# A change to a kernel

A Trainium2 kernel in raw Bass. Each change is traced through the code before it is run; then its result is given, and at the end why.

## The kernel

This version passes the check below. Parts that the changes do not touch are left out, as marked.

~~~python
import numpy as np
import concourse.bass as bass
from concourse import mybir
from contextlib import ExitStack
NB = 128
T = 64
D = 128
NG = 16
H = 16
class Queues:
    def __init__(self, nc, ctx):
        self.nc, self.ctx = nc, ctx
        self.sems, self.count = {}, {}
        self.lists = {e: [] for e in ("pe", "act", "dve", "pool", "sp")}
    def add(self, eng, fn, waits=(), sig=None, inc=1):
        done = None
        if sig is not None:
            if sig not in self.sems:
                self.sems[sig] = self.ctx.enter_context(self.nc.semaphore("s_" + sig))
                self.count[sig] = 0
            self.count[sig] += inc
            done = (sig, self.count[sig])
        self.lists[eng].append((fn, tuple(w for w in waits if w is not None), sig, inc))
        return done
    def emit(self, eng, e):
        seen = {}
        for fn, waits, sig, inc in self.lists[eng]:
            need = {}
            for name, value in waits:
                need[name] = max(need.get(name, 0), value)
            for name, value in need.items():
# ... lines 32 to 38 left out
    def __init__(self, banks):
        self.banks, self.freed, self.n = banks, [()] * len(banks), 0
    def get(self):
        i = self.n % len(self.banks)
        self.n += 1
        return i, self.banks[i], self.freed[i]
    def free(self, i, *reads):
        self.freed[i] = reads
def decoder_kernel(nc, a, out):
    F32, F16, BF = mybir.dt.float32, mybir.dt.float16, mybir.dt.bfloat16
    ALU, ACT, AX = mybir.AluOpType, mybir.ActivationFunctionType, mybir.AxisListType
    SM = 8.0 ** -0.5
    with ExitStack() as ctx:
        q = Queues(nc, ctx)
        add = q.add
        def sb(name, cols, dt=F32, parts=128):
            return ctx.enter_context(nc.sbuf_tensor(name, [parts, cols], dt))
        banks = [ctx.enter_context(nc.psum_tensor(f"bank{i}", [128, 512], F32)) for i in range(8)]
        PS = Banks(banks)
        held = {}
        def load(name, dt=F32, t=None):
            shape = a[name].shape
            if t is None:
                t = sb("w_" + name, shape[1], dt, shape[0])
            add("sp", lambda e, t=t, n=name: e.dma_start(t[:, :], a[n]), sig="weights", inc=16)
            held[name] = t
            return t
        two = range(2)
        Qblk, PT, kp = [sb(f"Qblk{i}", 8192, F16) for i in two], [sb(f"PT{i}", 1024) for i in two], sb("kp", 2048)
        late = [Qblk[n][:, 2048 * i:2048 * i + 2048].bitcast(F32) for n in two for i in range(4)]
        WqT, WkT, WvT, Wpj = [load(n, t=late[i]) for i, n in enumerate(("WqT", "WkT", "WvT", "Wpj"))]
        Wfc, Wpr = load("Wfc", t=late[4][:, 0:512]), load("Wpr", t=late[4][:, 512:1024])
        lnb = load("lnbrep", t=late[5][:, 0:512])
# ... lines 72 to 79 left out
        lnw, ident, ones2, jm = load("lnw"), load("ident"), load("ones2"), load("jm")
        place = {k: load("place_" + k, F16) for k in ("qh", "ql", "kh", "kl")}
        tmask, jmask2 = load("tmask"), load("jmask2")
        sel = sb("sel", 2048, BF)
        n_w = len(held)
        weights = ("weights", 16 * n_w)
        ones = sb("ones", 128)
        mhalf = sb("mhalf", 4)
        o1 = add("dve", lambda e: e.memset(ones[:, :], 1.0), sig="const")
        o2 = add("dve", lambda e: e.memset(mhalf[:, :], -0.5), sig="const")
        Wqf, Wkf, Mh = sb("Wqf", 512), sb("Wkf", 512), sb("Mh", 2048)
        onesb, qbias = sb("onesb", 128, BF), sb("qbias", 512, BF)
        nbeta, biasA, bias2, bias3 = sb("nbeta", 512), sb("biasA", 128), sb("bias2", 128), sb("bias3", 128)
        tfc, Aw = sb("tfc", 512, F16), sb("Aw", 512)
        o3 = add("dve", lambda e: e.memset(onesb[:, :], 1.0), sig="const")
        o4 = add("dve", lambda e: e.memset(qbias[:, :], 0.0), sig="const")
        def prep():
            def pe(fns, waits, sig="w_pe"):
                for f in fns[:-1]:
                    add("pe", f, waits)
                    waits = ()
                return add("pe", fns[-1], waits, sig=sig)
            ready = [add("dve", lambda e: e.tensor_copy(sel[:, :], selw[:, :]), [weights], sig="w_dve")]
            for W, f, dst in ((WqT, fq, Wqf), (WkT, fk, Wkf)):
                i, bk, fr = PS.get()
                m = pe([lambda e, W=W, f=f, bk=bk, c=c: e.matmul(bk[:, c * 64:c * 64 + 64], W[:, c * 128:c * 128 + 128], f[:, :], start=True, stop=True)
                        for c in range(8)], [weights, *fr])
                r = add("act", lambda e, bk=bk, dst=dst: e.activation(dst[:, :], bk[:, :], ACT.Copy), [m], sig="w_act")
                PS.free(i, r)
                ready.append(r)
            i, bk, fr = PS.get()
            fns = []
            for c in range(8):
                o = bk[0:1, c * 64:c * 64 + 64]
                fns.append(lambda e, o=o, c=c: e.matmul(o, bqT[:, c:c + 1], fq[:, :], start=True, stop=False))
                fns.append(lambda e, o=o, c=c: e.matmul(o, bkT[:, c:c + 1], fk[:, :], start=False, stop=True))
            m = pe(fns, fr)
            rest = [bk[0:1, :], brow[0], brow[1]]
            r = o4
            for n in range(3):
                o = qbias[32 * n:32 * n + 1, :]
                r = add("dve", lambda e, n=n, o=o: e.tensor_copy(o, rest[n]), [m, r], sig="w_dve")
                if n < 2:
                    r = add("dve", lambda e, n=n, o=o: e.tensor_copy(brow[2], o), [r], sig="w_dve")
                    r = add("dve", lambda e, n=n, o=o: e.tensor_tensor(rest[n + 1], rest[n], brow[2], ALU.subtract), [r], sig="w_dve")
            PS.free(i, r)
            ready.append(r)
# ... lines 127 to 139 left out
            def acc(lhs, rhs, row, n):
                fns = [lambda e, c=c, bk=bk: e.matmul(bk[:, 0:128], lhs[:, c * 128:c * 128 + 128], rhs[:, c * 128:c * 128 + 128],
                                                      start=(c == 0), stop=(c == n - 1 and row is None)) for c in range(n)]
                if row is not None:
                    fns.append(lambda e, bk=bk: e.matmul(bk[:, 0:128], ones[0:1, 0:128], row[0:1, :], start=False, stop=True))
                return fns
# ... lines 146 to 159 left out
            for n, W in enumerate((Wfc, Wpr)):
                c = add("dve", lambda e, n=n, W=W: e.tensor_reduce(colsum[:, n:n + 1], W[:, :], AX.X, ALU.add, apply_absolute_value=True),
                        [weights], sig="w_dve")
            i, bk, fr = PS.get()
            m = pe([lambda e, bk=bk: e.matmul(bk[:, 0:2], ones[:, :], colsum[:, :], start=True, stop=True)], [c, *fr])
            h1 = add("dve", lambda e, bk=bk: e.tensor_scalar(hg[:, 0:2], bk[:, 0:2], 1.0 / 65536, 1e-6, ALU.mult, ALU.add), [m], sig="w_dve")
            PS.free(i, h1)
            h2 = add("dve", lambda e: e.tensor_scalar(hg[:, 2:4], hg[:, 0:2], -0.5, None, ALU.mult), [h1], sig="w_dve")
            h3 = add("dve", lambda e: e.tensor_scalar(hg[:, 0:2], hg[:, 0:2], 0.5, None, ALU.mult), [h2], sig="w_dve")
            for n, (W, dst) in enumerate(((Wfc, tfc), (Wpr, tpr))):
                t1 = add("dve", lambda e, n=n, W=W: e.tensor_scalar(tmp[:, :], W[:, :], hg[:, 2 + n:3 + n], None, ALU.is_lt), [h3], sig="w_dve")
                h3 = add("dve", lambda e, n=n, W=W, dst=dst: e.scalar_tensor_tensor(dst[:, :], W[:, :], hg[:, n:n + 1], tmp[:, :], ALU.is_gt, ALU.subtract),
                         [t1], sig="w_dve")
            for c in range(4):
                h4 = add("dve", lambda e, c=c: e.tensor_scalar(Aw[:, c * 128:c * 128 + 128], tpr[:, c * 128:c * 128 + 128], lnw[:, c:c + 1], None, ALU.mult),
                         [h3], sig="w_dve")
            ready.append(h4)
            i, bk, fr = PS.get()
            m = pe(acc(lnb, tpr, None, 4), [h3, *fr])
            r = add("act", lambda e, bk=bk: e.activation(bias3[:, :], bk[:, 0:128], ACT.Copy), [m], sig="w_act")
            PS.free(i, r)
            ready.append(r)
            return ready
        prepared = [o3, *prep()]
        xs, xT, cxT = [sb(f"xs{i}", 512) for i in two], [sb(f"xT{i}", 512) for i in two], [sb(f"cxT{i}", 512) for i in two]
        qn, prod, qT = [sb(f"qn{i}", 512) for i in two], sb("prod", 512), sb("qT", 2048)
        dsum, Dv, DT, xb = sb("dsum", 64), sb("Dv", 128), sb("DT", 128), sb("xb", 512)
        GT, Cb = [sb(f"GT{i}", 512) for i in range(3)], [sb(f"Cb{i}", 512) for i in range(4)]
        x1, x1b, x1T = [sb(f"x1{i}", 512) for i in two], [sb(f"x1b{i}", 512) for i in range(3)], sb("x1T", 512)
        Qh, Ql = [sb(f"Qh{i}", 512, F16) for i in two], [sb(f"Ql{i}", 512, F16) for i in two]
        Qs, Ks = [sb(f"Qs{i}", 512, F16) for i in two], [sb(f"Ks{i}", 2048, F16) for i in two]
        Vblk = [sb(f"Vblk{i}", 2048) for i in two]
        mx, Mrow = [sb(f"mx{i}", 64) for i in two], sb("Mrow", 256, BF)
        OT = [sb(f"OT{i}", 256) for i in two]
        rs, cn, cT = [sb(f"rs{i}", 32, F32, 64) for i in two], [sb(f"cn{i}", 256, F32, 64) for i in two], [sb(f"cT{i}", 128) for i in two]
        x2, x2b = [sb(f"x2{i}", 512) for i in two], [sb(f"x2b{i}", 512) for i in two]
        x2h, x2l = sb("x2h", 512, F16), sb("x2l", 512, F16)
        g, gT = [sb(f"g{i}", 512) for i in range(4)], [sb(f"gT{i}", 512) for i in two]
        yo = [sb(f"yo{i}", 512) for i in two]
        stats = {k: (sb("st" + k, 24), sb("mv" + k, 8), sb("ve" + k, 4), sb("rstd" + k, 4)) for k in "1234"}
        V4 = [v[:, :].rearrange("p (n c) -> p n c", c=32) for v in Vblk]
        vset = None
        for n in two:
            vset = add("pool", lambda e, n=n: e.memset(Vblk[n][:, :], 0.0), [vset], sig="const_pool")
            vset = add("pool", lambda e, n=n: e.memset(V4[n][0:64, :, 8:9], 1.0), [vset], sig="const_pool")
            vset = add("pool", lambda e, n=n: e.memset(V4[n][64:128, :, 17:18], 1.0), [vset], sig="const_pool")
        vset = add("pool", lambda e: e.memset(Mrow[64:128, :], 0.0), [vset], sig="const_pool")
        vset = add("pool", lambda e: e.memset(Dv[:, :], 0.0), [vset], sig="const_pool")
        last = {(k, n): prepared for k in ("Qblk", "PT") for n in two}
        got = {}
        def loads_x(s):
            p = s % 2
            got["xs", s] = add("sp", lambda e: e.dma_start(xs[p][:, :], a["x_nat"][s]), last.get(("xs", p), ()), sig=f"dma_xs{p}", inc=16)
            got["xT", s] = add("sp", lambda e: e.dma_start(xT[p][:, :], a["xT"][s]), last.get(("xT", p), ()), sig=f"dma_xT{p}", inc=16)
        def loads_c(s):
            p = s % 2
            got["cxT", s] = add("sp", lambda e: e.dma_start(cxT[p][:, :], a["cxT"][s]), last.get(("cxT", p), ()), sig=f"dma_cx{p}", inc=16)
        def layernorm(k, x, summed, eps=1e-5):
            st, mv, ve, rstd = stats[k]
            for t in range(4):
                b = add("dve", lambda e, t=t: e.bn_stats(st[:, 6 * t:6 * t + 6], x[:, t * 128:t * 128 + 128]), [summed[t], *last.get(("st", k), ())], sig="ln_st" + k)
            for t in range(4):
                m = add("dve", lambda e, t=t: e.bn_aggr(mv[:, 2 * t:2 * t + 2], st[:, 6 * t:6 * t + 6]), [b, *last.get(("st", k), ())], sig="ln_mv" + k)
            v = add("pool", lambda e: e.tensor_scalar(ve[:, :], mv[:, 1::2], eps, 1.0, ALU.add, ALU.mult), [m], sig="ln_ve" + k)
            r = add("pool", lambda e: e.tensor_tensor(rstd[:, :], ve[:, :], mhalf[:, :], ALU.pow), [v, o2], sig="ln_r" + k)
            done = []
            for t in range(4):
                done.append(add("dve", lambda e, t=t: e.tensor_scalar(
                    x[:, t * 128:t * 128 + 128], x[:, t * 128:t * 128 + 128], mv[:, 2 * t:2 * t + 1], rstd[:, t:t + 1], ALU.subtract, ALU.mult),
                    [r, m], sig="ln_x" + k))
            last["st", k] = (done[-1],)
            return done
        def stage_a(s):
            p = s % 2
            h = {}
            ch = []
            def kexp(t):
                i, bk, fr = PS.get()
                m = add("pe", lambda e: e.matmul(bk[:, :], xT[p][:, t * 128:t * 128 + 128], Wkf[:, :], start=True, stop=True),
                        [got["xT", s], *prepared, *fr], sig="a_k")
                h["k", t] = add("act", lambda e: e.activation(kp[:, t * 512:t * 512 + 512], bk[:, :], ACT.Exp),
                                [m, *last.get("kp", ())], sig="a_kexp")
                PS.free(i, h["k", t])
            def qexp(t):
                n = t % 2
                i, bk, fr = PS.get()
                add("pe", lambda e: e.matmul(bk[:, :], xT[p][:, t * 128:t * 128 + 128], Wqf[:, :], start=True, stop=False), [got["xT", s], *fr])
                m = add("pe", lambda e: e.matmul(bk[:, :], onesb[:, :], qbias[:, :], start=False, stop=True), (), sig="a_q")
                if t == 3:
                    last["xT", p] = (m,)
                h["q", t] = add("act", lambda e: e.activation(qn[n][:, :], bk[:, :], ACT.Exp), [m, *last.get(("qn", n), ())], sig="a_qexp")
                PS.free(i, h["q", t])
            def ksum(t):
                n = t % 2
                i, bk, fr = PS.get()
                m = add("pe", lambda e: e.matmul(bk[:, :], ones2[:, :], kp[:, t * 512:t * 512 + 512], start=True, stop=True), [h["k", t], *fr], sig="a_ks")
                d = add("dve", lambda e: e.tensor_tensor(prod[:, :], qn[n][:, :], bk[:, :], ALU.mult), [m, h["q", t], *last.get("prod", ())], sig="a_pr")
                PS.free(i, d)
                d = add("dve", lambda e: e.tensor_reduce(dsum[:, t * 16:t * 16 + 16], prod[:, :].rearrange("p (h f) -> p h f", f=32), AX.X, ALU.add), [d], sig="a_ds")
                last["prod"] = (d,)
                d = add("dve", lambda e: e.tensor_scalar(dsum[:, t * 16:t * 16 + 16], dsum[:, t * 16:t * 16 + 16], 1e-6, None, ALU.add), [d], sig="a_ds")
                h["D", t] = add("dve", lambda e: e.reciprocal(Dv[:, t * 16:t * 16 + 16], dsum[:, t * 16:t * 16 + 16]), [d, vset, *last.get("Dv", ())], sig="a_dv")
                v = qn[n][:, :].rearrange("p (h f) -> p h f", f=32)
                h["qn", t] = add("pool", lambda e: e.tensor_tensor(v, v, Dv[:, t * 16:t * 16 + 16].unsqueeze(2).to_broadcast([128, 16, 32]), ALU.mult), [h["D", t], vset], sig="a_qn")
            def qturn(t):
                n = t % 2
                i, bk, fr = PS.get()
                for g_ in range(4):
                    m = add("pe", lambda e, g_=g_: e.transpose(bk[:, g_ * 128:g_ * 128 + 128], qn[n][:, g_ * 128:g_ * 128 + 128], ident[:, :]),
                            [h["qn", t], *fr], sig="a_qT")
                last["qn", n] = (m,)
                o = qT[:, :].rearrange("p (g n) -> p g n", g=4)[:, :, t * 128:t * 128 + 128]
                h["qT", t] = add("act", lambda e: e.activation(o, bk[:, :].rearrange("p (g n) -> p g n", g=4), ACT.Copy), [m, *last.get("qT", ())], sig="a_qTe")
                PS.free(i, h["qT", t])
            def dturn():
                i, bk, fr = PS.get()
                m = add("pe", lambda e: e.transpose(bk[:, 0:128], Dv[:, :], ident[:, :]), [h["D", 3], *fr], sig="a_DT")
                last["Dv"] = (m, h["qn", 3])
                h["DT"] = add("act", lambda e: e.activation(DT[:, :], bk[:, 0:128], ACT.Copy), [m, *last.get("DT", ())], sig="a_DTe")
                PS.free(i, h["DT"])
            def gmat(b):
                t, r0 = b // 2, 64 * (b % 2)
                i, bk, fr = PS.get()
                m = add("pe", lambda e: e.matmul(bk[:, :], xs[p][r0:r0 + 64, t * 128:t * 128 + 128], kp[r0:r0 + 64, t * 512:t * 512 + 512], start=True, stop=True),
                        [got["xs", s], h["k", t], *fr], sig="a_g")
                if b == 7:
                    last["kp"] = (m,)
                    h["gend"] = m
                n = b % 3
                eng, f = (("act", lambda e: e.activation(GT[n][:, :], bk[:, :], ACT.Copy)) if b % 2 else ("dve", lambda e: e.tensor_copy(GT[n][:, :], bk[:, :])))
                h["G", b] = add(eng, f, [m, *last.get(("GT", n), ())], sig="a_ge_" + eng)
                PS.free(i, h["G", b])
            def cmat(b):
                i, bk, fr = PS.get()
                n, n4 = b % 3, b % 4
                for hh in range(H):
                    g_, j = hh // 4, hh % 4
                    m = add("pe", lambda e, hh=hh, g_=g_, j=j: e.matmul(
                        bk[32 * j:32 * j + 32, g_ * 128:g_ * 128 + 128], GT[n][:, hh * 32:hh * 32 + 32], Mh[:, hh * 128:hh * 128 + 128], start=True, stop=True),
                        [h["G", b], *fr] if hh == 0 else (), sig="a_c" if hh == 15 else None)
                last["GT", n] = (m,)
                eng, f = (("dve", lambda e: e.tensor_copy(Cb[n4][:, :], bk[:, :])) if b % 2 else ("act", lambda e: e.activation(Cb[n4][:, :], bk[:, :], ACT.Copy)))
                h["C", b] = add(eng, f, [m, *last.get(("Cb", n4), ())], sig="a_ce_" + eng)
                PS.free(i, h["C", b])
            def outp(t):
                i, bk, fr = PS.get()
                for bb in range(2):
                    add("pe", lambda e, bb=bb: e.matmul(bk[64 * bb:64 * bb + 64, 0:128], DT[:, 64 * bb:64 * bb + 64], nbeta[:, t * 128:t * 128 + 128], start=True, stop=False),
                        [h["DT"], *fr])
                for g_ in range(4):
                    for bb in range(2):
                        b = 2 * t + bb
                        m = add("pe", lambda e, g_=g_, bb=bb, b=b: e.matmul(
                            bk[64 * bb:64 * bb + 64, 0:128], qT[:, g_ * 512 + b * 64:g_ * 512 + b * 64 + 64], Cb[b % 4][:, g_ * 128:g_ * 128 + 128],
                            start=False, stop=(g_ == 3)), [h["C", b], h["qT", t]], sig="a_o" if (g_, bb) == (3, 1) else None)
                for bb in range(2):
                    last["Cb", (2 * t + bb) % 4] = (m,)
                if t == 3:
                    last["qT"] = last["DT"] = (m,)
                h["r", t] = add("dve", lambda e: e.tensor_tensor(x1[p][:, t * 128:t * 128 + 128], bk[:, 0:128], xb[:, t * 128:t * 128 + 128], ALU.add),
                                [m, h["xb"], *last.get(("x1", p), ())], sig="a_r")
                PS.free(i, h["r", t])
            def xbias():
                o = xb[:, :].rearrange("p (t d) -> p t d", t=4)
                h["xb"] = add("pool", lambda e: e.tensor_tensor(o, xs[p][:, :].rearrange("p (t d) -> p t d", t=4), biasA[:, :].unsqueeze(1).to_broadcast([128, 4, 128]), ALU.add),
                              [got["xs", s], vset, *prepared, *last.get("xb", ())], sig="a_xb")
            def norm():
                last["xb"] = (h["r", 3],)
                last["xs", p] = (h["gend"], h["xb"])
                x = layernorm("1", x1[p], [h["r", t] for t in range(4)])
                got["x1", s] = x
                n = s % 3
                got["x1b", s] = add("pool", lambda e: e.tensor_tensor(x1b[n][:, :].rearrange("p (t d) -> p t d", t=4), x1[p][:, :].rearrange("p (t d) -> p t d", t=4),
                                                                    bias2[:, :].unsqueeze(1).to_broadcast([128, 4, 128]), ALU.add),
                                    [x[-1], *last.get(("x1b", n), ())], sig="a_x1b")
            ch = [xbias]
            for t in range(4):
                ch.append(lambda t=t: kexp(t))
                ch.append(lambda t=t: qexp(t) if t < 2 else None)
            ch.append(lambda: gmat(0))
            for t in range(4):
                ch.append(lambda t=t: ksum(t))
                ch.append(lambda t=t: gmat(t + 1) if t < 2 else cmat(t - 2))
                ch.append(lambda t=t: qturn(t))
                if t < 2:
                    ch.append(lambda t=t: qexp(t + 2))
            ch.append(dturn)
            for b in range(2, 8):
                ch.append(lambda b=b: gmat(b + 1) if b < 7 else None)
                ch.append(lambda b=b: cmat(b))
                if b % 2:
                    ch.append(lambda b=b: outp(b // 2 - 1))
            ch.append(lambda: outp(3))
            ch.append(norm)
            return ch
        hb = {}
        Q5 = [t[:, :].rearrange("p (g b j n) -> p g b j n", g=4, b=8, j=4) for t in Qblk]
        def stage_b1(s):
            p = s % 2
            h = hb[s] = {}
            def flip():
                i, bk, fr = PS.get()
                for t in range(4):
                    m = add("pe", lambda e, t=t: e.transpose(bk[:, t * 128:t * 128 + 128], x1[p][:, t * 128:t * 128 + 128], ident[:, :]), [got["x1", s][t], *fr], sig="a_xT")
                last["x1", p] = (m, got["x1b", s])
                h["x1T"] = add("act", lambda e: e.activation(x1T[:, :], bk[:, :], ACT.Copy), [m, *last.get("x1T", ())], sig="a_x1T")
                PS.free(i, h["x1T"])
            def proj(k, W, src, ready, bias):
                n = "qk".index(k)
                i, bk, fr = PS.get()
                m = add("pe", lambda e: e.matmul(bk[:, :], W[:, :], src[:, :], start=True, stop=True), [ready, *fr], sig="b_p")
                free = last.get(("Qh", n), ())
                hi = add("act", lambda e: e.activation(Qh[n][:, :], bk[:, :], ACT.Identity, bias=bias[:, 0:1]), [m, *free], sig="b_hi")
                h["hi" + k] = hi
                h["lo" + k] = add("dve", lambda e: e.scalar_tensor_tensor(Ql[n][:, :], bk[:, :], bias[:, 0:1], Qh[n][:, :], ALU.add, ALU.subtract), [hi, *free], sig="b_lo")
                PS.free(i, h["lo" + k])
                return m
            def spread(k, g_, out, free):
                n = "qk".index(k)
                i, bk, fr = PS.get()
                sl = slice(g_ * 128, g_ * 128 + 128)
                add("pe", lambda e: e.matmul(bk[:, :], place[k + "h"][:, sl], Qh[n][:, :], start=True, stop=False), [h["hi" + k], *fr])
                m = add("pe", lambda e: e.matmul(bk[:, :], place[k + "l"][:, sl], Ql[n][:, :], start=False, stop=True), [h["lo" + k]], sig="b_pl")
                if g_ == 3:
                    last["Qh", n] = (m,)
                r = add("act", lambda e: e.activation(out, bk[:, :], ACT.Copy), [m, *free], sig="b_ple")
                PS.free(i, r)
                return r
            def kproj():
                proj("k", xWk, cxT[p], got["cxT", s], xbk)
            def qproj():
                last["x1T"] = (proj("q", xWq, x1T, h["x1T"], xbq),)
            def kspread(g_):
                h["K", g_] = spread("k", g_, Ks[p][:, g_ * 512:g_ * 512 + 512], last.get(("Ks", p), ()))
            def qspread(g_):
                n = g_ % 2
                r = spread("q", g_, Qs[n][:, :], last.get(("Qs", n), ()))
                for j in range(4):
                    k = add("dve", lambda e, j=j: e.tensor_scalar(Q5[p][:, g_, :, j, :], Qs[n][:, :].rearrange("p (b n) -> p b n", b=8), jm[:, j:j + 1], None, ALU.mult),
                            [r, *last.get(("Qblk", p), ())], sig="b_qb")
                h["Q", g_] = k
                last["Qs", n] = (k,)
            def vproj():
                i, bk, fr = PS.get()
                for t in range(4):
                    m = add("pe", lambda e, t=t: e.matmul(bk[:, t * 128:t * 128 + 128], cxT[p][:, t * 128:t * 128 + 128], xWv[:, :], start=True, stop=True),
                            [got["cxT", s], *fr], sig="b_v")
                last["cxT", p] = (m,)
                b3 = bk[:, :].rearrange("p (n c) -> p n c", c=8)
                add("act", lambda e: e.activation(V4[p][0:64, :, 0:8], b3[0:64], ACT.Copy), [m, vset, *last.get(("V", p), ())], sig="b_ve")
                h["V"] = add("act", lambda e: e.activation(V4[p][64:128, :, 9:17], b3[64:128], ACT.Copy), (), sig="b_ve")
                PS.free(i, h["V"])
            def score(b):
                i, bk, fr = PS.get()
                for g_ in range(4):
                    for jj in range(2):
                        m = add("pe", lambda e, g_=g_, jj=jj: e.matmul(
                            bk[:, (2 * g_ + jj) * 64:(2 * g_ + jj) * 64 + 64], Q5[p][:, g_, b, 2 * jj:2 * jj + 2, :],
                            Ks[p][:, g_ * 512 + b * 64:g_ * 512 + b * 64 + 64], start=True, stop=True),
                            [h["Q", g_], h["K", g_], *fr], sig="b_s" if (g_, jj) == (3, 1) else None)
                h["mx", b] = add("dve", lambda e: e.tensor_reduce(mx[p][:, b * 8:b * 8 + 8], bk[:, :].rearrange("p (n k) -> p n k", k=64), AX.X, ALU.max),
                                 [m, *last.get(("mx", p), ())], sig="b_mx")
                PS.free(i, h["mx", b])
            ch = [kproj, lambda: kspread(0), flip, lambda: kspread(1), qproj, lambda: kspread(2), lambda: kspread(3), vproj]
            ch += [lambda g_=g_: qspread(g_) for g_ in range(4)]
            ch += [lambda b=b: score(b) for b in range(8)]
            return ch
        def stage_b2(s):
            p = s % 2
            h = hb[s]
            def rows():
                i, bk, fr = PS.get()
                m = add("pe", lambda e: e.transpose(bk[0:64, 0:128], mx[p][:, :], ident[:, :]), [h["mx", 7], *fr], sig="b_mT")
                last["mx", p] = (m,)
                h["M"] = add("dve", lambda e: e.tensor_tensor(Mrow[0:64, :].rearrange("p (a n) -> p a n", a=2), bk[0:64, 0:128].unsqueeze(1).to_broadcast([64, 2, 128]),
                                                           jmask2[:, :].rearrange("p (a n) -> p a n", a=2), ALU.mult), [m, *last.get("M", ())], sig="b_M")
                PS.free(i, h["M"])
            def prob(t, hf):
                n = t % 2
                i, bk, fr = PS.get()
                for gg in range(2):
                    g_ = 2 * hf + gg
                    for bb in range(2):
                        b = 2 * t + bb
                        o = bk[64 * bb:64 * bb + 64, gg * 256:gg * 256 + 256]
                        add("pe", lambda e, o=o, g_=g_, b=b: e.matmul(o, Ks[p][:, g_ * 512 + b * 64:g_ * 512 + b * 64 + 64], Q5[p][:, g_, b, :, :], start=True, stop=False),
                            [h["M"], vset, *fr])
                    for bb in range(2):
                        b = 2 * t + bb
                        o = bk[64 * bb:64 * bb + 64, gg * 256:gg * 256 + 256]
                        c = (b * 4 + g_) * 64
                        m = add("pe", lambda e, o=o, c=c: e.matmul(o, sel[:, c:c + 64], Mrow[:, :], start=False, stop=True), (), sig="b_st")
                if (t, hf) == (3, 1):
                    last["M"] = last["Qblk", p] = last["Ks", p] = (m,)
                h["P", t, hf] = add("act", lambda e: e.activation(PT[n][:, hf * 512:hf * 512 + 512], bk[:, :], ACT.Exp, scale=SM), [m, *last.get(("PT", n), ())], sig="b_exp")
                PS.free(i, h["P", t, hf])
            def pv(t):
                n = t % 2
                i, bk, fr = PS.get()
                for hh in range(H):
                    g_, j = hh // 4, hh % 4
                    m = add("pe", lambda e, hh=hh, g_=g_, j=j: e.matmul(bk[32 * j:32 * j + 32, g_ * 64:g_ * 64 + 64], V4[p][:, t * 16 + hh, :], PT[n][:, hh * 64:hh * 64 + 64],
                                                                    start=True, stop=True), [h["P", t, 0], h["P", t, 1], h["V"], *fr] if hh == 0 else (), sig="b_pv" if hh == 15 else None)
                last["PT", n] = (m,)
                if t == 3:
                    last["V", p] = (m,)
                h["O", t] = add("dve", lambda e: e.tensor_copy(OT[n][:, :], bk[:, 0:256]), [m, *last.get(("OT", n), ())], sig="b_oe")
                PS.free(i, h["O", t])
            def unflip(t):
                n = t % 2
                i, bk, fr = PS.get()
                for g_ in range(4):
                    m = add("pe", lambda e, g_=g_: e.transpose(bk[0:64, g_ * 128:g_ * 128 + 128], OT[n][:, g_ * 64:g_ * 64 + 64], ident[:, :]), [h["O", t], *fr], sig="b_tr")
                last["OT", n] = (m,)
                b3 = bk[0:64, :].rearrange("p (h c) -> p h c", c=32)
                r3_ = rs[n][:, :].rearrange("p (h c) -> p h c", c=2)
                d = add("dve", lambda e: e.reciprocal(r3_, b3[:, :, 8:18:9]), [m, *last.get(("rs", n), ())], sig="b_rs")
                for bb in range(2):
                    c = add("dve", lambda e, bb=bb: e.tensor_tensor(cn[n][:, bb * 128:bb * 128 + 128].rearrange("p (h c) -> p h c", c=8), b3[:, :, 9 * bb:9 * bb + 8],
                                                              r3_[:, :, bb:bb + 1].to_broadcast([64, 16, 8]), ALU.mult), [d, *last.get(("cn", n), ())], sig="b_cn")
                last["rs", n] = (c,)
                h["c", t] = c
                PS.free(i, c)
            def reflip(t):
                n = t % 2
                i, bk, fr = PS.get()
                for bb in range(2):
                    m = add("pe", lambda e, bb=bb: e.transpose(bk[:, bb * 64:bb * 64 + 64], cn[n][:, bb * 128:bb * 128 + 128], ident[0:64, 0:64]), [h["c", t], *fr], sig="b_tr2")
                last["cn", n] = (m,)
                h["cT", t] = add("act", lambda e: e.activation(cT[n][:, :], bk[:, 0:128], ACT.Copy), [m, *last.get(("cT", n), ())], sig="b_cT")
                PS.free(i, h["cT", t])
            def outp(t):
                n = t % 2
                i, bk, fr = PS.get()
                m = add("pe", lambda e: e.matmul(bk[:, 0:128], cT[n][:, :], xWo[:, :], start=True, stop=True), [h["cT", t], *fr], sig="b_o")
                last["cT", n] = (m,)
                h["r", t] = add("dve", lambda e: e.tensor_tensor(x2[p][:, t * 128:t * 128 + 128], bk[:, 0:128], x1b[s % 3][:, t * 128:t * 128 + 128], ALU.add),
                                [m, got["x1b", s], *last.get(("x2", p), ())], sig="b_r")
                PS.free(i, h["r", t])
                if t == 3:
                    last["x1b", s % 3] = (h["r", 3],)
            def norm():
                x = layernorm("2", x2[p], [h["r", t] for t in range(4)])
                got["x2", s] = x
                got["x2b", s] = add("pool", lambda e: e.tensor_tensor(x2b[p][:, :].rearrange("p (t d) -> p t d", t=4), x2[p][:, :].rearrange("p (t d) -> p t d", t=4),
                                                                    bias3[:, :].unsqueeze(1).to_broadcast([128, 4, 128]), ALU.add),
                                    [x[-1], *last.get(("x2b", p), ())], sig="b_x2b")
            ch = []
            ch.append(rows)
            ch.append(lambda: prob(0, 0))
            ch.append(lambda: prob(0, 1))
            for t in range(4):
                if t < 3:
                    ch.append(lambda t=t: prob(t + 1, 0))
                    ch.append(lambda t=t: prob(t + 1, 1))
                ch.append(lambda t=t: pv(t))
                if t:
                    ch.append(lambda t=t: reflip(t - 1))
                ch.append(lambda t=t: unflip(t))
                if t:
                    ch.append(lambda t=t: outp(t - 1))
            ch.append(lambda: reflip(3))
            ch.append(lambda: outp(3))
            ch.append(norm)
            return ch
        def stage_c(s):
            p = s % 2
            h = {}
            ch = []
            st, mv, ve, rstd = stats["4"]
            def flip():
                i, bk, fr = PS.get()
                for t in range(4):
                    m = add("pe", lambda e, t=t: e.transpose(bk[:, t * 128:t * 128 + 128], x2[p][:, t * 128:t * 128 + 128], ident[:, :]), [got["x2", s][t], *fr], sig="b_xT")
                last["x2", p] = (m, got["x2b", s])
                hi = add("act", lambda e: e.activation(x2h[:, :], bk[:, :], ACT.Copy), [m, *last.get("x2T", ())], sig="b_x2h")
                got["x2T", s] = add("dve", lambda e: e.tensor_tensor(x2l[:, :], bk[:, :], x2h[:, :], ALU.subtract), [hi, *last.get("x2T", ())], sig="b_x2l")
                PS.free(i, got["x2T", s])
            def up():
                for t in range(4):
                    i, bk, fr = PS.get()
                    sl = slice(t * 128, t * 128 + 128)
                    add("pe", lambda e, bk=bk, sl=sl: e.matmul(bk[:, :], x2h[:, sl], tfc[:, :], start=True, stop=False), [got["x2T", s], *fr])
                    m = add("pe", lambda e, bk=bk, sl=sl: e.matmul(bk[:, :], x2l[:, sl], tfc[:, :], start=False, stop=True), (), sig="c_up")
                    h["g", t] = add("act", lambda e, bk=bk, t=t: e.activation(g[t][:, :], bk[:, :], ACT.Gelu), [m, *last.get(("g", t), ())], sig="c_g")
                    PS.free(i, h["g", t])
                last["x2T"] = (m,)
            def stat():
                for t in range(4):
                    b = add("dve", lambda e, t=t: e.bn_stats(st[:, 6 * t:6 * t + 6], g[t][:, :]), [h["g", t], *last.get("st4", ())], sig="c_st")
                for t in range(4):
                    m = add("dve", lambda e, t=t: e.bn_aggr(mv[:, 2 * t:2 * t + 2], st[:, 6 * t:6 * t + 6]), [b], sig="c_mv")
                v = add("pool", lambda e: e.tensor_scalar(ve[:, :], mv[:, 1::2], 1e-5, 1.0, ALU.add, ALU.mult), [m], sig="c_ve")
                h["rstd"] = add("pool", lambda e: e.tensor_tensor(rstd[:, :], ve[:, :], mhalf[:, :], ALU.pow), [v, o2], sig="c_rstd")
            def norm4(t):
                n = t % 2
                h["gn", t] = add("dve", lambda e: e.tensor_scalar(g[t][:, :], g[t][:, :], mv[:, 2 * t:2 * t + 1], rstd[:, t:t + 1], ALU.subtract, ALU.mult),
                                 [h["rstd"]], sig="c_gn")
                last["st4"] = (h["gn", t],)
                i, bk, fr = PS.get()
                for c in range(4):
                    m = add("pe", lambda e, c=c: e.transpose(bk[:, c * 128:c * 128 + 128], g[t][:, c * 128:c * 128 + 128], ident[:, :]), [h["gn", t], *fr], sig="c_tr")
                last["g", t] = (m,)
                h["gT", t] = add("act", lambda e: e.activation(gT[n][:, :], bk[:, :], ACT.Copy), [m, *last.get(("gT", n), ())], sig="c_gT")
                PS.free(i, h["gT", t])
            def down(t):
                n = t % 2
                i, bk, fr = PS.get()
                for c in range(4):
                    m = add("pe", lambda e, c=c: e.matmul(bk[:, 0:128], gT[n][:, c * 128:c * 128 + 128], Aw[:, c * 128:c * 128 + 128], start=(c == 0), stop=(c == 3)),
                            [h["gT", t], *fr] if c == 0 else (), sig="c_dn" if c == 3 else None)
                last["gT", n] = (m,)
                h["r", t] = add("dve", lambda e: e.tensor_tensor(yo[p][:, t * 128:t * 128 + 128], bk[:, 0:128], x2b[p][:, t * 128:t * 128 + 128], ALU.add),
                                [m, got["x2b", s], *last.get(("yo", p), ())], sig="c_r")
                PS.free(i, h["r", t])
                if t == 3:
                    last["x2b", p] = (h["r", 3],)
            def norm():
                x = layernorm("3", yo[p], [h["r", t] for t in range(4)])
                got["y", s] = add("sp", lambda e: e.dma_start(out[s], yo[p][:, :]), [x[-1]], sig=f"dma_y{p}", inc=16)
                last["yo", p] = (got["y", s],)
            ch.append(flip)
            ch.append(up)
            ch.append(stat)
            for t in range(4):
                ch.append(lambda t=t: norm4(t))
                if t:
                    ch.append(lambda t=t: down(t - 1))
            ch.append(lambda: down(3))
            ch.append(norm)
            return ch
        loads_x(0)
        loads_x(1)
        loads_c(0)
        for step in range(NG + 3):
            if 0 < step < NG - 1:
                loads_x(step + 1)
            if 0 < step < NG:
                loads_c(step)
            parts = []
            if 0 <= step - 3 < NG:
                parts.append(stage_c(step - 3))
            if 0 <= step - 2 < NG:
                parts.append(stage_b2(step - 2))
            if 0 <= step - 1 < NG:
                parts.append(stage_b1(step - 1))
            if step < NG:
                parts.append(stage_a(step))
            order = sorted(((k + 0.5) / len(ch), n, k) for n, ch in enumerate(parts) for k in range(len(ch)))
            for _, n, k in order:
                parts[n][k]()
        add("sp", lambda e: e.nop(), [got["y", NG - 2], got["y", NG - 1]])
        block = ctx.enter_context(nc.Block())
        @block.sync
        def _(e):
            q.emit("sp", e)
        @block.gpsimd
        def _(e):
            q.emit("pool", e)
        @block.scalar
        def _(e):
            q.emit("act", e)
        @block.vector
        def _(e):
            q.emit("dve", e)
        @block.tensor
        def _(e):
            q.emit("pe", e)
# ... lines 628 to 637 left out
        for part, reps in (("h", high), ("l", (3 - sum(high),))):
# ... lines 639 to 647 left out
def kernel(**inputs):
# ... lines 649 to 652 left out
    A = {}
# ... lines 654 to 656 left out
    def pairs(W):
        return W.reshape(8, 128, -1).transpose(1, 0, 2).reshape(128, -1)
# ... lines 659 to 689 left out
    for name, v in A.items():
        v = np.ascontiguousarray(v)
        arrays["in_" + name] = v
        aps[name] = nc.dram_tensor("in_" + name, v.shape, mybir.dt.from_np(v.dtype), kind="ExternalInput").ap()
    o = nc.dram_tensor("out_y", (NG, 128, 512), mybir.dt.float32, kind="ExternalOutput").ap()
# ... lines 695 to 699 left out
~~~

## The check

Each version is built for the chip and then run in the instruction-level simulator with its race detector on. The run must end, and the outputs must be finite and agree with the reference within bounds. A version can fail by a data race, a semaphore race, a deadlock, NaN or inf, wrong values, a read of memory that it has not written, or a refusal by the build. The simulator fills memory that was never written with NaN and refuses most reads of bytes that still belong to an earlier tile. The race detector takes semaphore waits and drains, with what follows from them, as order. Queue order serves between TensorE's matmuls and transposes, except in the row-tile case below; on another engine it does not order a compute instruction's write after an earlier compute instruction's read, whatever the distance. It also counts as data races, when nothing orders them, two engines on one PSUM bank and 32-partition quadrant, reads included; two matmuls from different row tiles of one tiling mode into one bank and quadrant; and two Pool instructions in which different Q7 cores both read or both write the same 16 partitions, the cores being counted from each operand's start partition. A wait on an engine's compute instruction covers its earlier compute instructions. Most reads of SBUF or PSUM bytes last written under another tensor's name are refused, padding included.

## Change 1, to the kernel above

~~~diff
--- before.py
+++ after.py
@@ -87,7 +87,8 @@
         mhalf = sb("mhalf", 4)
         o1 = add("dve", lambda e: e.memset(ones[:, :], 1.0), sig="const")
         o2 = add("dve", lambda e: e.memset(mhalf[:, :], -0.5), sig="const")
-        Wqf, Wkf, Mh = sb("Wqf", 512), sb("Wkf", 512), sb("Mh", 2048)
+        Mh = sb("Mh", 2048)
+        Wqf, Wkf = [(sb(f"W{k}fh", 512, F16), sb(f"W{k}fl", 512, F16)) for k in "qk"]
         onesb, qbias = sb("onesb", 128, BF), sb("qbias", 512, BF)
         nbeta, biasA, bias2, bias3 = sb("nbeta", 512), sb("biasA", 128), sb("bias2", 128), sb("bias3", 128)
         tfc, Aw = sb("tfc", 512, F16), sb("Aw", 512)
@@ -104,7 +105,8 @@
                 i, bk, fr = PS.get()
                 m = pe([lambda e, W=W, f=f, bk=bk, c=c: e.matmul(bk[:, c * 64:c * 64 + 64], W[:, c * 128:c * 128 + 128], f[:, :], start=True, stop=True)
                         for c in range(8)], [weights, *fr])
-                r = add("act", lambda e, bk=bk, dst=dst: e.activation(dst[:, :], bk[:, :], ACT.Copy), [m], sig="w_act")
+                r = add("act", lambda e, bk=bk, dst=dst: e.activation(dst[0][:, :], bk[:, :], ACT.Copy), [m], sig="w_act")
+                r = add("dve", lambda e, bk=bk, dst=dst: e.tensor_tensor(dst[1][:, :], bk[:, :], dst[0][:, :], ALU.subtract), [r], sig="w_dve")
                 PS.free(i, r)
                 ready.append(r)
             i, bk, fr = PS.get()
@@ -182,6 +184,7 @@
             return ready
         prepared = [o3, *prep()]
         xs, xT, cxT = [sb(f"xs{i}", 512) for i in two], [sb(f"xT{i}", 512) for i in two], [sb(f"cxT{i}", 512) for i in two]
+        xh, xl = [sb(f"xh{i}", 512, F16) for i in two], [sb(f"xl{i}", 512, F16) for i in two]
         qn, prod, qT = [sb(f"qn{i}", 512) for i in two], sb("prod", 512), sb("qT", 2048)
         dsum, Dv, DT, xb = sb("dsum", 64), sb("Dv", 128), sb("DT", 128), sb("xb", 512)
         GT, Cb = [sb(f"GT{i}", 512) for i in range(3)], [sb(f"Cb{i}", 512) for i in range(4)]
@@ -211,6 +214,11 @@
             p = s % 2
             got["xs", s] = add("sp", lambda e: e.dma_start(xs[p][:, :], a["x_nat"][s]), last.get(("xs", p), ()), sig=f"dma_xs{p}", inc=16)
             got["xT", s] = add("sp", lambda e: e.dma_start(xT[p][:, :], a["xT"][s]), last.get(("xT", p), ()), sig=f"dma_xT{p}", inc=16)
+        def split_x(s):
+            p = s % 2
+            hi = add("pool", lambda e: e.tensor_copy(xh[p][:, :], xT[p][:, :]), [got["xT", s], vset, *last.get(("xhl", p), ())], sig="a_xh")
+            got["xhl", s] = add("pool", lambda e: e.tensor_tensor(xl[p][:, :], xT[p][:, :], xh[p][:, :], ALU.subtract), [hi], sig="a_xl")
+            last["xT", p] = (got["xhl", s],)
         def loads_c(s):
             p = s % 2
             got["cxT", s] = add("sp", lambda e: e.dma_start(cxT[p][:, :], a["cxT"][s]), last.get(("cxT", p), ()), sig=f"dma_cx{p}", inc=16)
@@ -232,21 +240,24 @@
         def stage_a(s):
             p = s % 2
             h = {}
-            ch = []
+            def logits(bk, t, W, stop, waits, sig):
+                sl = slice(t * 128, t * 128 + 128)
+                add("pe", lambda e: e.matmul(bk[:, :], xh[p][:, sl], W[0][:, :], start=True, stop=False), waits)
+                add("pe", lambda e: e.matmul(bk[:, :], xh[p][:, sl], W[1][:, :], start=False, stop=False))
+                return add("pe", lambda e: e.matmul(bk[:, :], xl[p][:, sl], W[0][:, :], start=False, stop=stop), (), sig=sig)
             def kexp(t):
                 i, bk, fr = PS.get()
-                m = add("pe", lambda e: e.matmul(bk[:, :], xT[p][:, t * 128:t * 128 + 128], Wkf[:, :], start=True, stop=True),
-                        [got["xT", s], *prepared, *fr], sig="a_k")
+                m = logits(bk, t, Wkf, True, [got["xhl", s], *prepared, *fr], "a_k")
                 h["k", t] = add("act", lambda e: e.activation(kp[:, t * 512:t * 512 + 512], bk[:, :], ACT.Exp),
                                 [m, *last.get("kp", ())], sig="a_kexp")
                 PS.free(i, h["k", t])
             def qexp(t):
                 n = t % 2
                 i, bk, fr = PS.get()
-                add("pe", lambda e: e.matmul(bk[:, :], xT[p][:, t * 128:t * 128 + 128], Wqf[:, :], start=True, stop=False), [got["xT", s], *fr])
+                logits(bk, t, Wqf, False, [got["xhl", s], *fr], None)
                 m = add("pe", lambda e: e.matmul(bk[:, :], onesb[:, :], qbias[:, :], start=False, stop=True), (), sig="a_q")
                 if t == 3:
-                    last["xT", p] = (m,)
+                    last["xhl", p] = (m,)
                 h["q", t] = add("act", lambda e: e.activation(qn[n][:, :], bk[:, :], ACT.Exp), [m, *last.get(("qn", n), ())], sig="a_qexp")
                 PS.free(i, h["q", t])
             def ksum(t):
@@ -332,26 +343,19 @@
                 got["x1b", s] = add("pool", lambda e: e.tensor_tensor(x1b[n][:, :].rearrange("p (t d) -> p t d", t=4), x1[p][:, :].rearrange("p (t d) -> p t d", t=4),
                                                                     bias2[:, :].unsqueeze(1).to_broadcast([128, 4, 128]), ALU.add),
                                     [x[-1], *last.get(("x1b", n), ())], sig="a_x1b")
-            ch = [xbias]
+            order = [(0.1, xbias)]
             for t in range(4):
-                ch.append(lambda t=t: kexp(t))
-                ch.append(lambda t=t: qexp(t) if t < 2 else None)
-            ch.append(lambda: gmat(0))
-            for t in range(4):
-                ch.append(lambda t=t: ksum(t))
-                ch.append(lambda t=t: gmat(t + 1) if t < 2 else cmat(t - 2))
-                ch.append(lambda t=t: qturn(t))
+                order.append((0.7, lambda t=t: kexp(t)))
                 if t < 2:
-                    ch.append(lambda t=t: qexp(t + 2))
-            ch.append(dturn)
-            for b in range(2, 8):
-                ch.append(lambda b=b: gmat(b + 1) if b < 7 else None)
-                ch.append(lambda b=b: cmat(b))
-                if b % 2:
-                    ch.append(lambda b=b: outp(b // 2 - 1))
-            ch.append(lambda: outp(3))
-            ch.append(norm)
-            return ch
+                    order.append((0.9, lambda t=t: qexp(t)))
+            order += [(0.9, lambda: ksum(0)), (0.9, lambda: gmat(0)), (0.9, lambda: ksum(1)), (0.9, lambda: gmat(1)), (1.1, lambda: cmat(0)),
+                      (0.5, lambda: qturn(0)), (0.9, lambda: qexp(2)), (0.9, lambda: gmat(2)), (1.1, lambda: cmat(1)), (0.5, lambda: qturn(1)),
+                      (0.9, lambda: ksum(2)), (0.9, lambda: qexp(3)), (0.9, lambda: gmat(3)), (1.1, lambda: cmat(2)), (0.9, lambda: ksum(3)),
+                      (0.9, lambda: gmat(4)), (0.5, lambda: qturn(2)), (1.1, lambda: cmat(3)), (0.9, lambda: gmat(5)), (0.1, dturn),
+                      (0.5, lambda: qturn(3)), (1.2, lambda: outp(0)), (1.1, lambda: cmat(4)), (0.9, lambda: gmat(6)), (1.1, lambda: cmat(5)),
+                      (1.2, lambda: outp(1)), (0.9, lambda: gmat(7)), (1.1, lambda: cmat(6)), (1.2, lambda: outp(2)), (1.1, lambda: cmat(7)), (1.5, None),
+                      (1.2, lambda: outp(3)), (0.5, norm)]
+            return order
         hb = {}
         Q5 = [t[:, :].rearrange("p (g b j n) -> p g b j n", g=4, b=8, j=4) for t in Qblk]
         def stage_b1(s):
@@ -420,10 +424,12 @@
                 h["mx", b] = add("dve", lambda e: e.tensor_reduce(mx[p][:, b * 8:b * 8 + 8], bk[:, :].rearrange("p (n k) -> p n k", k=64), AX.X, ALU.max),
                                  [m, *last.get(("mx", p), ())], sig="b_mx")
                 PS.free(i, h["mx", b])
-            ch = [kproj, lambda: kspread(0), flip, lambda: kspread(1), qproj, lambda: kspread(2), lambda: kspread(3), vproj]
-            ch += [lambda g_=g_: qspread(g_) for g_ in range(4)]
-            ch += [lambda b=b: score(b) for b in range(8)]
-            return ch
+            order = [(0.9, kproj), (0.9, vproj), (1.5, None)]
+            order += [(0.45, lambda g_=g_: kspread(g_)) for g_ in range(4)]
+            order += [(0.45, flip), (1.0, None), (0.9, qproj), (1.5, None)]
+            order += [(0.45, lambda g_=g_: qspread(g_)) for g_ in range(4)]
+            order += [(0.8, None)] + [(0.3, lambda b=b: score(b)) for b in range(8)] + [(1.0, None)]
+            return order
         def stage_b2(s):
             p = s % 2
             h = hb[s]
@@ -504,28 +510,25 @@
                 got["x2b", s] = add("pool", lambda e: e.tensor_tensor(x2b[p][:, :].rearrange("p (t d) -> p t d", t=4), x2[p][:, :].rearrange("p (t d) -> p t d", t=4),
                                                                     bias3[:, :].unsqueeze(1).to_broadcast([128, 4, 128]), ALU.add),
                                     [x[-1], *last.get(("x2b", p), ())], sig="b_x2b")
-            ch = []
-            ch.append(rows)
-            ch.append(lambda: prob(0, 0))
-            ch.append(lambda: prob(0, 1))
+            order = [(0.1, rows), (0.5, None)]
+            order += [(0.6, lambda t=t, hf=hf: prob(t, hf)) for t in range(2) for hf in range(2)]
             for t in range(4):
-                if t < 3:
-                    ch.append(lambda t=t: prob(t + 1, 0))
-                    ch.append(lambda t=t: prob(t + 1, 1))
-                ch.append(lambda t=t: pv(t))
+                order.append((0.75, lambda t=t: pv(t)))
+                if t < 2:
+                    order.append((0.6, lambda t=t: prob(t + 2, 0)))
                 if t:
-                    ch.append(lambda t=t: reflip(t - 1))
-                ch.append(lambda t=t: unflip(t))
-                if t:
-                    ch.append(lambda t=t: outp(t - 1))
-            ch.append(lambda: reflip(3))
-            ch.append(lambda: outp(3))
-            ch.append(norm)
-            return ch
+                    order.append((0.25, lambda t=t: unflip(t - 1)))
+                if t < 2:
+                    order.append((0.6, lambda t=t: prob(t + 2, 1)))
+                if t > 1:
+                    order.append((0.15, lambda t=t: reflip(t - 2)))
+                    order.append((0.25, lambda t=t: outp(t - 2)))
+            order += [(0.4, None), (0.25, lambda: unflip(3)), (0.15, lambda: reflip(2)), (0.4, None), (0.25, lambda: outp(2)), (0.5, None),
+                      (0.15, lambda: reflip(3)), (0.5, None), (0.25, lambda: outp(3)), (0.5, norm)]
+            return order
         def stage_c(s):
             p = s % 2
             h = {}
-            ch = []
             st, mv, ve, rstd = stats["4"]
             def flip():
                 i, bk, fr = PS.get()
@@ -578,19 +581,18 @@
                 x = layernorm("3", yo[p], [h["r", t] for t in range(4)])
                 got["y", s] = add("sp", lambda e: e.dma_start(out[s], yo[p][:, :]), [x[-1]], sig=f"dma_y{p}", inc=16)
                 last["yo", p] = (got["y", s],)
-            ch.append(flip)
-            ch.append(up)
-            ch.append(stat)
+            order = [(0.5, flip), (0.8, None), (1.9, up), (1.0, None), (0.1, stat), (2.5, None)]
             for t in range(4):
-                ch.append(lambda t=t: norm4(t))
+                order.append((0.5, lambda t=t: norm4(t)))
+                order.append((0.4, None))
                 if t:
-                    ch.append(lambda t=t: down(t - 1))
-            ch.append(lambda: down(3))
-            ch.append(norm)
-            return ch
+                    order.append((1.0, lambda t=t: down(t - 1)))
+            order += [(1.0, lambda: down(3)), (0.5, norm)]
+            return order
         loads_x(0)
         loads_x(1)
         loads_c(0)
+        split_x(0)
         for step in range(NG + 3):
             if 0 < step < NG - 1:
                 loads_x(step + 1)
@@ -605,9 +607,17 @@
                 parts.append(stage_b1(step - 1))
             if step < NG:
                 parts.append(stage_a(step))
-            order = sorted(((k + 0.5) / len(ch), n, k) for n, ch in enumerate(parts) for k in range(len(ch)))
-            for _, n, k in order:
-                parts[n][k]()
+            if step + 1 < NG:
+                parts.append([(1.0, None), (0.1, lambda: split_x(step + 1)), (1.0, None)])
+            order = []
+            for n, part in enumerate(parts):
+                whole, before = sum(c for c, _ in part), 0.0
+                for k, (c, f) in enumerate(part):
+                    if f is not None:
+                        order.append(((before + c / 2) / whole, n, k, f))
+                    before += c
+            for _, _, _, f in sorted(order, key=lambda o: o[:3]):
+                f()
         add("sp", lambda e: e.nop(), [got["y", NG - 2], got["y", NG - 1]])
         block = ctx.enter_context(nc.Block())
         @block.sync
~~~

### Trace

1. The hunks in order.
   - Weights: `Wqf`, `Wkf` turn from one fp32 [128,512] tensor each into an F16 pair.
   - prep: ACT writes `dst[0]`, a new DVE subtract writes `dst[1]`, signal `w_dve`.
   - New `xh`, `xl`, two F16 [128,512] each.
   - `split_x`: two Pool instructions, signals `a_xh`, `a_xl`; it sets `last["xT", p]`.
   - `logits`: three F16 matmuls replace one fp32 matmul in `kexp` and `qexp`; `qexp(3)` sets `last["xhl", p]`.
   - All five stage lists become weighted, reordered lists.
   - The step loop gets a `split_x(step + 1)` part and a weighted sort.

2. Weight split. ACT copies the bank to `dst[0]`. The DVE subtract waits on it, reads one PSUM input and one SBUF input, and writes F16 to SBUF. That is legal: the Trainium skill's PSUM page allows one tensor input from PSUM. `PS.free(i, r)` holds the DVE event, which follows the ACT read. `ready` now holds only the DVE event; does that cover `dst[0]`? Yes, since the DVE event waited on ACT and waits carry on. `w_dve` is still raised by DVE alone. The lambda binds `bk` and `dst` as defaults.

3. Who waits for the weights? `kexp(0)` waits on `*prepared`. `qexp` does not, but `kexp(0)` is earlier on the PE queue and has already held it. Unseen prep lines might use `Wqf`; this is not guessed at.

4. Space. The weight pairs cost the same 4096 B as before, and `xh`, `xl` add 4 x 1024 = 4096 B. Printed tensors:
   - `Qblk` 32768, `PT` 8192, `kp` 8192, place 4096, `sel` 4096, `jmask2` 1024, ident and ones2 1024: 59392.
   - ones, mhalf, W pairs, `Mh`, onesb, qbias, nbeta, three biases, `tfc`, `Aw`: 20752, giving 80144.
   - xs/xT/cxT 12288, `xh`/`xl` 4096, qn/prod/qT 14336, dsum to xb 3328, GT/Cb 14336, x1 group 12288: 140816.
   - Qh/Ql 4096, Qs/Ks 10240, Vblk 16384, mx/Mrow 1024, OT 2048, rs/cn/cT 3328: 177936.
   - x2/x2b 8192, x2h/x2l 2048, g/gT 12288, yo 4096, stats 640: 205200.
   
   The usable space is about 208 KiB, so about 7,600 B remain for the loads whose shapes are not printed. Four 128-column cross weights would take 2048 of it. The total cannot be closed, so space stays a small risk.

5. `split_x`, first trips. `split_x(0)` stands after `loads_x(0)`. At step 0, `split_x(1)` reads `xT[1]`, loaded by `loads_x(1)` before the loop. At step 7, `loads_x(8)` comes first, then `split_x(8)`. At step 14, `loads_x(15)` then `split_x(15)`; step 15 has no split part. The lambda is called in its own iteration, so `step` is right. Each waits on `got["xT", s]`.

6. Is `xT` overwritten too early? `loads_x(2)` at step 1 waits on `got["xhl", 0]`, set before the loop. This event is the second Pool instruction, and a wait covers earlier ones. No other reader of `xT` is left among the printed lines. The DMA count 16 on `dma_xT0` is consumed before the next DMA, so increments do not mix.

7. Are `xh`, `xl` overwritten too early? `split_x(2)` in step 1 waits on `last["xhl", 0]`, the `a_q` matmul of `qexp(3)` in step 0. All four `kexp` and the other `qexp` stand earlier on PE. The Pool read of `xh` by the old subtract is covered too, because that matmul followed `a_xl`. Inside one split, the subtract waits on `hi`, as the GPSIMD page of the Trainium skill asks when cores may differ. All operands start at partition 0, and `vset` orders them after the half-partition memsets.

8. Matmul group. `kexp`: start, middle, stop. `qexp`: start, two middles with stop False, then the bias matmul with stop True. Both operands are F16 in each new one. Dropping low x low costs about 2^-22 relative, and low parts of small weights fall to F16 subnormals with absolute error near 3e-8. Neither is large beside exp of ordinary logits. `sig=None` returns None for q, and it is not used.

9. Every wait is a value returned by an earlier `add`, so program order satisfies all waits; a cycle cannot form. What can break is a `last` snapshot taken before its reader is added, or a missing key. The midpoints increase inside each part, so each part keeps its own order.

10. stage_a. `qn`: `qexp(2)` follows `qturn(0)`, `qexp(3)` follows `qturn(1)`. `ksum(2)` and `ksum(3)` follow their `qexp`. GT: `gmat(3)` after `cmat(0)`, 4 after 1, 5 after 2, 6 after 3, 7 after `cmat(4)`. Cb: `cmat(4)`, `cmat(5)` after `outp(0)`; `cmat(6)`, `cmat(7)` after `outp(1)`. `dturn` follows `ksum(3)`, so `h["D", 3]` and `h["qn", 3]` exist. `outp(0)` follows `dturn`, `qturn(0)`, `cmat(1)`; `outp(3)` follows `qturn(3)` and `cmat(7)`. `gmat(7)` sets `last["kp"]` after every `ksum`. `dsum` has no own release, but the reduce waits on this step's product on DVE, which covers the older reciprocal.

11. stage_b1. Could moving `vproj` up release `cxT` early? `kproj` precedes it on PE, so `last["cxT", p]` covers both. `vproj` needs `last["V", p]`, set by `pv(3)` one step earlier for the same parity; the stage_b2 of this step uses the other parity. `Ks`, `Qblk`, `mx` go likewise. `flip` precedes `qproj`; the spreads follow their projections; scores come last.

12. stage_b2 unrolled: rows, prob 0 and 1, pv0, prob(2,0), prob(2,1), pv1, prob(3,0), unflip0, prob(3,1), pv2, unflip1, reflip0, outp0, pv3, unflip2, reflip1, outp1, unflip3, reflip2, outp2, reflip3, outp3, norm. PT: prob 2 follows pv0, prob 3 follows pv1. OT: pv2 follows unflip0, pv3 follows unflip1. cn: unflip2 follows reflip0, unflip3 follows reflip1. cT: reflip2 follows outp0, reflip3 follows outp1. All four rotations hold.

13. stage_c. norm4(2) follows down(0), norm4(3) follows down(1), so `gT` holds. `x2h` waits on the previous `up`. Across steps, `x2`, `x2b`, `x1`, `x1b` (three deep) and `yo` were released a step before their writers.

14. Banks. Each chunk gets and frees its bank inside itself, so any chunk order leaves `freed[i]` right. For the row-tiled `gmat` pairs, bank reuse waits on an evacuation that waited on the matmul.

15. Weighing. No fault was found. The riskiest new access is the Pool rewrite of `xh[p]`, closed by `*last.get(("xhl", p), ())` with `last["xhl", p] = (m,)`. Left open are the space for the unprinted tensors and unseen prep lines. The forecast is a pass.

Verdict before the run: it passes the check (chance of passing: 85 in 100).

### Result

The version passed the check.

## Why change 1 passed

A near version failed with a data race:

~~~text
RaceCondition: Single-core race (core 0)
WRITE(Cb0) without proper synchronization with prior op READ(Cb0) which is PE instruction #210, but this WRITE is only synchronized with PE instructions through #207.
Prior Instruction I-7161 :  PE Matmult out=[dt.float32@bank0_set:[[512, 64], [1, 128]]] in=[dt.float32@Cb0_set:[[512, 128], [1, 128]], dt.float32@qT_set:[[2048, 128], [1, 64]]] start_tensor_calc=False stop_tensor_calc=False tile_size=(128, 64) tile_position=(0, 0) 
Current Instruction I-907 : ACT Activation wait:S[s_a_c]>=5 out=[dt.float32@Cb0_set:[[512, 128], [1, 512]]] in=[dt.float32@bank7_set:[[512, 128], [1, 512]], 0, 1, 0] func=ActivationFunctionType.Copy  update:S[s_a_ce_act]++1
~~~

From that version to this one:

~~~diff
--- before.py
+++ after.py
@@ -353,5 +353,5 @@
                       (0.9, lambda: ksum(2)), (0.9, lambda: qexp(3)), (0.9, lambda: gmat(3)), (1.1, lambda: cmat(2)), (0.9, lambda: ksum(3)),
                       (0.9, lambda: gmat(4)), (0.5, lambda: qturn(2)), (1.1, lambda: cmat(3)), (0.9, lambda: gmat(5)), (0.1, dturn),
-                      (0.5, lambda: qturn(3)), (1.1, lambda: cmat(4)), (1.2, lambda: outp(0)), (0.9, lambda: gmat(6)), (1.1, lambda: cmat(5)),
+                      (0.5, lambda: qturn(3)), (1.2, lambda: outp(0)), (1.1, lambda: cmat(4)), (0.9, lambda: gmat(6)), (1.1, lambda: cmat(5)),
                       (1.2, lambda: outp(1)), (0.9, lambda: gmat(7)), (1.1, lambda: cmat(6)), (1.2, lambda: outp(2)), (1.1, lambda: cmat(7)), (1.5, None),
                       (1.2, lambda: outp(3)), (0.5, norm)]
~~~

The easiest place to break is the ring of four `Cb` buffers in the new stage_a order. `cmat(4)` writes `Cb[0]` again, and its copy waits on `last.get(("Cb", n4), ())`, looked up when the chunk is traced. The lookup finds the right reader only if `outp(0)`, which sets `last["Cb", (2 * t + bb) % 4] = (m,)`, was traced first. Here `(1.2, lambda: outp(0)), (1.1, lambda: cmat(4))` does that. `cmat(5)` follows too, and `cmat(6)` and `cmat(7)` follow `outp(1)`.

The near version swapped that pair. Its message names an ACT copy into `Cb0` that waits only for `S[s_a_c]>=5`. The fifth `a_c` is `cmat(4)` of step 0, where no `outp` had yet set the key. The PE instruction #210 reads `Cb0` with `qT`, beyond #207, so it is a matmul of `outp`, very likely `outp(0)`. The deciding rule, from code and message, is that a wait on PE covers its instructions only up to the one waited for.

The new halves `xh` and `xl` hold as well: `split_x` waits on `last["xhl", p]`, the final matmul of `qexp(3)` one step earlier, and the reload of `xT[p]` waits on the `a_xl` subtract.

On a chip. No chip run of this version is shown, and a pass in the simulator leaves that open.

The trace in hindsight. The forecast was right. Step 10 decided it: it set `cmat(4)` and `cmat(5)` after `outp(0)`, and for `cmat(4)` that is the very order that the near version lacked; step 9 had named the risk of a `last` snapshot taken too early. Step 1 miscounts: four stage lists become weighted, those of `stage_a`, `stage_b1`, `stage_b2` and `stage_c`, not five; the `split_x` part is new. Step 13 is false for one buffer: it lists `yo` among those "released a step before their writers". `yo[p]` is released in `stage_c(s - 2)` at step s + 1 and written at step s + 3, two steps later. The byte total of 205200 in step 4 recounts correctly, but it infers the widths of the place tensors, `jmask2`, `ident` and `ones2`, which it lists as printed; the pass settles that the build found space. Steps 3 and 4 left doubts on unprinted prep lines and loads; the check met no fault there.

To carry over. When chunks that look up `last` while being traced are reordered, check for each rotating buffer that the chunk recording its reader still comes before the chunk that writes the slot again, as `outp(0)` before `cmat(4)`.
